# Rescheduling the window write-backs, one block permutation, the distance and mask steps, and the second half of the query normalisation across Sync, Scalar and Vector

A Trainium2 kernel in raw Bass, reviewed for correctness before it was run.

## The reference

~~~python
import numpy as np
import jax
import jax.numpy as jnp
def _softmax(x, axis=-1):
    return jax.nn.softmax(x, axis=axis)
def _gelu(x):
    return jax.nn.gelu(x, approximate=True)
def _silu(x):
    return jax.nn.silu(x)
def _sigmoid(x):
    return jax.nn.sigmoid(x)
def _layernorm(x, axis=-1, eps=1e-05):
    m = jnp.mean(x, axis=axis, keepdims=True)
    v = jnp.var(x, axis=axis, keepdims=True)
    return (x - m) / jnp.sqrt(v + eps)
def _scatter_add(tgt, idx, src, axis=0):
    return tgt.at[idx].add(src)
def _segment_sum(src, seg, n):
    return jax.ops.segment_sum(src, seg, n)
kernel_name = 'mk_cond_resid_d4_seqx_r8_c07b4d'
def setup_inputs(seed: int=0):
    np.random.seed(seed)
    _w = jnp.asarray
    def _rec_inputs():
        import jax
        import jax.numpy as jnp
        _rk = jax.random.key(seed)
        x = -7.109e-05 + 0.9999 * jax.random.normal(jax.random.fold_in(_rk, 1), (32, 32, 256), jnp.float32)
        _lenS = 32 - jax.random.randint(jax.random.fold_in(_rk, 7), (32,), 0, max(1, 32 // 4) + 1, jnp.int32)
        _lenS2 = 32 - jax.random.randint(jax.random.fold_in(_rk, 8), (32,), 0, max(1, 32 // 4) + 1, jnp.int32)
        itok_B_1_198 = jax.random.randint(jax.random.fold_in(_rk, 11), (32,), 1, 199, jnp.int32)
        itok_B_0_6 = jax.random.randint(jax.random.fold_in(_rk, 12), (32,), 0, 7, jnp.int32)
        itok_Bx257_0_4111 = jax.random.randint(jax.random.fold_in(_rk, 13), (32, 257), 0, 514, jnp.int32)
        itok_B_37_3939 = jax.random.randint(jax.random.fold_in(_rk, 14), (32,), 37, 3940, jnp.int32)
        itok_B_0_15 = jax.random.randint(jax.random.fold_in(_rk, 15), (32,), 0, 16, jnp.int32)
        return (x, itok_B_1_198, itok_B_0_6, itok_Bx257_0_4111, itok_B_37_3939, itok_B_0_15)
    x, itok_B_1_198, itok_B_0_6, itok_Bx257_0_4111, itok_B_37_3939, itok_B_0_15 = _rec_inputs()
    def _L0_cond_setup():
        import jax, jax.numpy as jnp
        import numpy as np
        B, C, T = (128, 32, 256)
        S, D = (200, 32)
        key = jax.random.key(seed)
        k1, k2, k3 = jax.random.split(key, 3)
        x = jax.random.normal(k1, (B, C, T), dtype=jnp.float32)
        conditions = jax.random.randint(k2, (B,), 0, S, dtype=jnp.int64)
        weights = jax.random.normal(k3, (S, C, D), dtype=jnp.float32) / jnp.sqrt(jnp.float32(C))
        return {'x': x, 'conditions': conditions, 'weights': weights}
    _L0_cond_all = _L0_cond_setup()
    _L0_cond_in = {k: v for k, v in _L0_cond_all.items() if k in ('weights',)}
    del _L0_cond_all
    def _L1_cond_setup():
        import jax, jax.numpy as jnp
        import numpy as np
        B, T, D_IN, D_OUT = (16, 256, 256, 256)
        N_ADAPTERS, RANK = (8, 16)
        key = jax.random.key(seed)
        k_x, k_w, k_a, k_b, k_s, k_idx = jax.random.split(key, 6)
        x = jax.random.normal(k_x, (B, T, D_IN), dtype=jnp.float32)
        W = jax.random.normal(k_w, (D_OUT, D_IN), dtype=jnp.float32) * (1.0 / np.sqrt(D_IN))
        A = jax.random.normal(k_a, (N_ADAPTERS, RANK, D_IN), dtype=jnp.float32) * 0.02
        Bm = jax.random.normal(k_b, (N_ADAPTERS, D_OUT, RANK), dtype=jnp.float32) * 0.02
        scalings = jnp.ones((N_ADAPTERS,), dtype=jnp.float32)
        adapter_idx = jax.random.randint(k_idx, (B,), 0, N_ADAPTERS, dtype=jnp.int32)
        return {'x': x, 'W': W, 'A': A, 'Bm': Bm, 'scalings': scalings, 'adapter_idx': adapter_idx}
    _L1_cond_all = _L1_cond_setup()
    _L1_cond_in = {k: v for k, v in _L1_cond_all.items() if k in ('W', 'A', 'Bm', 'scalings')}
    del _L1_cond_all
    def _L2_cond_setup():
        import jax, jax.numpy as jnp
        import numpy as np
        H, G, HD = (8, 4, 32)
        GSZ = H // G
        BLOCK = 16
        WINDOW = 128
        SCALE = 256.0 ** (-0.5)
        EPS = 1e-06
        THETA = 10000.0
        B, T, D = (16, 4, 256)
        NBLK = 257
        def _rms(x, scale):
            var = jnp.mean(x * x, axis=-1, keepdims=True)
            return x * jax.lax.rsqrt(var + EPS) * (1.0 + scale)
        def _rope(x, pos):
            half = HD // 2
            inv = 1.0 / THETA ** (jnp.arange(half, dtype=jnp.float32) / half)
            ang = pos[:, :, None].astype(jnp.float32) * inv
            cos = jnp.cos(ang)[:, None, :, :]
            sin = jnp.sin(ang)[:, None, :, :]
            x1, x2 = (x[..., :half], x[..., half:])
            return jnp.concatenate([x1 * cos - x2 * sin, x2 * cos + x1 * sin], axis=-1)
        key = jax.random.key(seed)
        ks = jax.random.split(key, 10)
        inv_d = 1.0 / np.sqrt(D)
        return {'x': jax.random.normal(ks[0], (B, T, D), jnp.float32), 'Wq': jax.random.normal(ks[1], (H * HD, D), jnp.float32) * inv_d, 'Wk': jax.random.normal(ks[2], (G * HD, D), jnp.float32) * inv_d, 'Wv': jax.random.normal(ks[3], (G * HD, D), jnp.float32) * inv_d, 'Wo': jax.random.normal(ks[4], (D, H * HD), jnp.float32) * inv_d, 'q_norm_scale': jax.random.normal(ks[5], (HD,), jnp.float32) * 0.02, 'k_norm_scale': jax.random.normal(ks[6], (HD,), jnp.float32) * 0.02, 'k_blocks': jax.random.normal(ks[7], (B * NBLK, G, BLOCK, HD), jnp.float32), 'v_blocks': jax.random.normal(ks[8], (B * NBLK, G, BLOCK, HD), jnp.float32), 'block_tables': jnp.arange(B * NBLK, dtype=jnp.int32).reshape(B, NBLK), 'kv_lens': jax.random.randint(ks[9], (B,), 0, 512, dtype=jnp.int32)}
    _L2_cond_all = _L2_cond_setup()
    _L2_cond_in = {k: v for k, v in _L2_cond_all.items() if k in ('Wq', 'Wk', 'Wv', 'Wo', 'q_norm_scale', 'k_norm_scale', 'k_blocks', 'v_blocks')}
    del _L2_cond_all
    def _L3_cond_setup():
        import jax, jax.numpy as jnp
        import numpy as np
        key = jax.random.key(seed)
        k1, k2, k3, k4 = jax.random.split(key, 4)
        B, S, IN, OUT, E = (64, 32, 256, 256, 16)
        bound = 1.0 / np.sqrt(IN)
        x = jax.random.normal(k1, (B, S, IN), dtype=jnp.float32)
        idx = jax.random.randint(k2, (B,), 0, E, dtype=jnp.int64)
        W = jax.random.uniform(k3, (E, IN, OUT), dtype=jnp.float32, minval=-bound, maxval=bound)
        b = jnp.full((E, OUT), 0.1, dtype=jnp.float32)
        return {'x': x, 'id': idx, 'W': W, 'b': b}
    _L3_cond_all = _L3_cond_setup()
    _L3_cond_in = {k: v for k, v in _L3_cond_all.items() if k in ('W', 'b')}
    del _L3_cond_all
    return {'x': x, 'itok_B_1_198': itok_B_1_198, 'itok_B_0_6': itok_B_0_6, 'itok_Bx257_0_4111': itok_Bx257_0_4111, 'itok_B_37_3939': itok_B_37_3939, 'itok_B_0_15': itok_B_0_15, 'L0_cond_weights': _L0_cond_in['weights'], 'L1_cond_W': _L1_cond_in['W'], 'L1_cond_A': _L1_cond_in['A'], 'L1_cond_Bm': _L1_cond_in['Bm'], 'L1_cond_scalings': _L1_cond_in['scalings'], 'L2_cond_Wq': _L2_cond_in['Wq'], 'L2_cond_Wk': _L2_cond_in['Wk'], 'L2_cond_Wv': _L2_cond_in['Wv'], 'L2_cond_Wo': _L2_cond_in['Wo'], 'L2_cond_q_norm_scale': _L2_cond_in['q_norm_scale'], 'L2_cond_k_norm_scale': _L2_cond_in['k_norm_scale'], 'L2_cond_k_blocks': _L2_cond_in['k_blocks'], 'L2_cond_v_blocks': _L2_cond_in['v_blocks'], 'L3_cond_W': _L3_cond_in['W'], 'L3_cond_b': _L3_cond_in['b']}
def reference(x, itok_B_1_198, itok_B_0_6, itok_Bx257_0_4111, itok_B_37_3939, itok_B_0_15, L0_cond_weights, L1_cond_W, L1_cond_A, L1_cond_Bm, L1_cond_scalings, L2_cond_Wq, L2_cond_Wk, L2_cond_Wv, L2_cond_Wo, L2_cond_q_norm_scale, L2_cond_k_norm_scale, L2_cond_k_blocks, L2_cond_v_blocks, L3_cond_W, L3_cond_b):
    import jax
    import jax.numpy as jnp
    def _L0_cond_ref(x, conditions, weights):
        import jax, jax.numpy as jnp
        import numpy as np
        B, C, T = (128, 32, 256)
        S, D = (200, 32)
        w = weights[conditions]
        return jnp.einsum('bct,bcd->bdt', x, w)
    def _L1_cond_ref(x, W, A, Bm, scalings, adapter_idx):
        import jax, jax.numpy as jnp
        import numpy as np
        B, T, D_IN, D_OUT = (16, 256, 256, 256)
        N_ADAPTERS, RANK = (8, 16)
        H = jnp.einsum('btd,od->bto', x, W)
        A_b = A[adapter_idx]
        B_b = Bm[adapter_idx]
        s_b = scalings[adapter_idx]
        xa = jnp.einsum('btd,brd->btr', x, A_b)
        delta = jnp.einsum('btr,bor->bto', xa, B_b)
        delta = jax.lax.stop_gradient(delta * s_b[:, None, None])
        return H + delta
    def _L2_cond_ref(x, Wq, Wk, Wv, Wo, q_norm_scale, k_norm_scale, k_blocks, v_blocks, block_tables, kv_lens):
        import jax, jax.numpy as jnp
        import numpy as np
        H, G, HD = (8, 4, 32)
        GSZ = H // G
        BLOCK = 16
        WINDOW = 128
        SCALE = 256.0 ** (-0.5)
        EPS = 1e-06
        THETA = 10000.0
        B, T, D = (16, 4, 256)
        NBLK = 257
        def _rms(x, scale):
            var = jnp.mean(x * x, axis=-1, keepdims=True)
            return x * jax.lax.rsqrt(var + EPS) * (1.0 + scale)
        def _rope(x, pos):
            half = HD // 2
            inv = 1.0 / THETA ** (jnp.arange(half, dtype=jnp.float32) / half)
            ang = pos[:, :, None].astype(jnp.float32) * inv
            cos = jnp.cos(ang)[:, None, :, :]
            sin = jnp.sin(ang)[:, None, :, :]
            x1, x2 = (x[..., :half], x[..., half:])
            return jnp.concatenate([x1 * cos - x2 * sin, x2 * cos + x1 * sin], axis=-1)
        Bx, Tx, _ = x.shape
        q = jnp.einsum('btd,od->bto', x, Wq).reshape(Bx, Tx, H, HD).transpose(0, 2, 1, 3)
        k = jnp.einsum('btd,od->bto', x, Wk).reshape(Bx, Tx, G, HD).transpose(0, 2, 1, 3)
        v = jnp.einsum('btd,od->bto', x, Wv).reshape(Bx, Tx, G, HD).transpose(0, 2, 1, 3)
        q = _rms(q, q_norm_scale)
        k = _rms(k, k_norm_scale)
        pos = kv_lens[:, None] + jnp.arange(Tx, dtype=jnp.int32)
        q = _rope(q, pos)
        k = _rope(k, pos)
        slot = pos // BLOCK
        off = pos % BLOCK
        blk = jnp.take_along_axis(block_tables, slot, axis=1)
        k_blocks = k_blocks.at[blk, :, off, :].set(k.transpose(0, 2, 1, 3))
        v_blocks = v_blocks.at[blk, :, off, :].set(v.transpose(0, 2, 1, 3))
        k_all = k_blocks[block_tables].transpose(0, 2, 1, 3, 4).reshape(Bx, G, -1, HD)
        v_all = v_blocks[block_tables].transpose(0, 2, 1, 3, 4).reshape(Bx, G, -1, HD)
        S = k_all.shape[2]
        qg = q.reshape(Bx, G, GSZ, Tx, HD)
        scores = jnp.einsum('bghtd,bgsd->bghts', qg, k_all) * SCALE
        kpos = jnp.arange(S, dtype=jnp.int32)
        allowed = (kpos[None, None, :] <= pos[:, :, None]) & (kpos[None, None, :] > pos[:, :, None] - WINDOW)
        scores = jnp.where(allowed[:, None, None, :, :], scores, -jnp.inf)
        p = jax.nn.softmax(scores, axis=-1)
        o = jnp.einsum('bghts,bgsd->bghtd', p, v_all).reshape(Bx, H, Tx, HD)
        o = o.transpose(0, 2, 1, 3).reshape(Bx, Tx, H * HD)
        return jnp.einsum('bto,do->btd', o, Wo)
    def _L3_cond_ref(x, id, W, b):
        import jax, jax.numpy as jnp
        import numpy as np
        Wg = W[id]
        bg = b[id]
        out = jnp.einsum('bsi,bio->bso', x, Wg) + bg[:, None, :]
        return out
    x = x + _L0_cond_ref(x, itok_B_1_198, L0_cond_weights)
    x = x + _L1_cond_ref(x, L1_cond_W, L1_cond_A, L1_cond_Bm, L1_cond_scalings, itok_B_0_6)
    x = x + _L2_cond_ref(x, L2_cond_Wq, L2_cond_Wk, L2_cond_Wv, L2_cond_Wo, L2_cond_q_norm_scale, L2_cond_k_norm_scale, L2_cond_k_blocks, L2_cond_v_blocks, itok_Bx257_0_4111, itok_B_37_3939)
    x = x + _L3_cond_ref(x, itok_B_0_15, L3_cond_W, L3_cond_b)
    return x
_drawn_inputs = setup_inputs
def setup_inputs(seed=0):
    import zlib
    import numpy as np
    out = dict(_drawn_inputs(seed))
    spreads = {'L1_cond_scalings': (1.0, 0.6), 'L3_cond_b': (0.10000000149011612, 0.6)}
    factors = {'L1_cond_A': 3.232,
     'L1_cond_Bm': 3.229,
     'L2_cond_Wk': 65.17,
     'L2_cond_q_norm_scale': 8.0,
     'L2_cond_k_norm_scale': 200.0,
     'L2_cond_k_blocks': 4.153}
    for name, (base, spread) in spreads.items():
        noise = np.random.default_rng([zlib.crc32(name.encode()), seed]).standard_normal(out[name].shape)
        drawn = base * np.exp(spread * noise) if base else spread * noise
        out[name] = jnp.asarray(drawn.astype(out[name].dtype))
    for name, factor in factors.items():
        out[name] = (out[name] * factor).astype(out[name].dtype)
    return out
~~~

## The kernel before

This version passed the check below.

Parts that the change does not touch are left out, as marked.

~~~python
from contextlib import ExitStack
import numpy as np
import concourse.bass as bass
from concourse import mybir
from concourse.alu_op_type import AluOpType as ALU
ACT = mybir.ActivationFunctionType
AX = mybir.AxisListType
F32 = mybir.dt.float32
BF16 = mybir.dt.bfloat16
I32 = mybir.dt.int32
P = 128
B, T, D = 32, 32, 256
KC = D // P
B4 = P // T
NT = B // B4
H, G, HD = 8, 4, 32
GS = H // G
KV = G * HD
BLOCK, WINDOW, NBLK = 16, 128, 257
SLOTS = 257
NPOOL = 16 * NBLK
SCALE = float(D) ** -0.5
EPS = 1e-6
THETA = 10000.0
ADAPTERS, RANK = 8, 16
EXPERTS = 16
NCOND = 200
KEYS = 160
KB = KEYS - P
WB = 11
WROWS = WB * BLOCK
SEQ_U = 11
UNITS = [(0, 11), (11, 11), (22, 10)]
NW = 3
NWI = B * NW
NEW0 = 0
WIN0 = NEW0 + B * T
NROWS = WIN0 + B * WROWS
BIG = 1e30
TURN, PV, TAIL = 6, 7, 12
AHEAD = 8
TWO_PI_HI = 6.28125
TWO_PI_MID = 0.0019350051879882812
TWO_PI_LO = 2 * np.pi - TWO_PI_HI - TWO_PI_MID
ROUND = 12582912.0
PI_SAFE = 3.1415925
EARLY = ("unit_seq", "unit_blk", "unit_row", "wr_seq", "wr_blk", "wr_row", "in_tile", "quad", "inv")
LATE = ("ident",)
# ... lines 49 to 84 left out
def program(nc, x, cond, adapter_idx, table, kv_lens, expert_ids, W0, W1, A1, B1, s1, Wq, Wk, Wv, Wo, q_norm, k_norm,
# ... lines 86 to 88 left out
    def sb(name, shape, dt=F32):
        return ctx.enter_context(nc.sbuf_tensor(name, shape, dt))
    def sem(name):
        return ctx.enter_context(nc.semaphore(name))
    with ctx:
        mix_rows = nc.dram_tensor("mix_rows", [B * T, T], F32).ap()
        kv_rows = nc.dram_tensor("kv_rows", [NROWS, 2 * KV], F32).ap()
        cst = sb("cst", [P, cols.width])
        def C(name, parts=P, a=0, b=None):
            lo, hi = cols.at[name]
            return cst[0:parts, lo + a:(hi if b is None else lo + b)]
        ident = C("ident")
        ones = sb("ones", [P, P])
# ... lines 102 to 108 left out
        AT = sb("AT", [P, KC, P])
        BT = sb("BT", [P, D])
# ... lines 111 to 170 left out
        VBD = xin[:, 0:4, :].rearrange("p n c -> p (n c)").rearrange("p (g b c) -> p g b c", g=2, b=B4)
        kvB = lambda g, c: kvB_own[:, g, c] if g < NT // 2 else xin[:, g, c]
        KT = sb("KT", [P, 2, B4, KEYS])
        QBD = sb("QBD", [P, 2, B4, G, GS * T])
        S = sb("S", [P, 2, 2, KEYS])
# ... lines 176 to 180 left out
        PTA = sb("PTA", [P, 3, 2, P])
        PTB = sb("PTB", [P, 2, 2, P])
        oT = sb("oT", [P, 2, B4, GS, T])
        x3T = sb("x3T", [P, 2, KC, P])
        NE = 4
# ... lines 186 to 193 left out
        bank = [ctx.enter_context(nc.psum_tensor(f"bank{i}", [P, 512], F32)) for i in range(8)]
# ... lines 195 to 204 left out
        s_perm = [sem(f"blocks_permuted{i}") for i in range(6)]
        s_winw = [sem(f"window_written{i}") for i in range(6)]
        s_neww = sem("new_rows_written")
        s_diag, s_brd, s_inr, s_cnt, s_val, s_nrow, s_rowf, s_rowT, s_rowi = (
            sem(n) for n in ("diagonals_ready", "blocks_broadcast", "writers_ready", "overwrites_counted", "valid_ready",
                             "new_row_found", "key_rows_ready", "key_rows_turned", "key_rows_int"))
        s_wt, s_wtA, s_wtD = sem("weights_turned"), sem("weights_kept_act"), sem("weights_kept_dve")
        s_mix = sem("mix_ready")
        s_l0, s_x1A, s_x1D = sem("mix_done"), sem("x1_kept_act"), sem("x1_kept_dve")
        s_xa, s_xas, s_l1, s_x2 = sem("down_done"), sem("down_kept"), sem("layer1_done"), sem("x2_kept")
        s_am = sem("adapter_mask_ready")
        s_kvp, s_kvk, s_qp, s_qk = sem("kv_projected"), sem("kv_kept"), sem("q_projected"), sem("q_kept")
        s_an, s_tr, s_rt = sem("angles_ready"), sem("trig_ready"), sem("rotation_ready")
        s_sqr, s_ss, s_rt2, s_nstep, s_rot2, s_kready, s_qready = (
            sem(n) for n in ("squares_ready", "sums_ready", "roots_ready", "norm_step", "rotated_half", "k_ready", "q_ready"))
        s_hi, s_dist, s_mask = sem("middles_ready"), sem("distances_ready"), sem("masks_ready")
        dist = lambda g: pr[:, g % 2, g // 2 % 2, :, :]
        s_kvA = [sem(f"kvA_loaded{i}") for i in range(B)]
        s_kvB = [sem(f"kvB_loaded{i}") for i in range(NT)]
        s_kt, s_kta, s_ktb, s_qt = sem("k_turned"), sem("kA_kept"), sem("kB_kept"), sem("q_kept_diagonal")
        s_qz, s_vbd = sem("q_diagonal_zeroed"), sem("v_diagonal_ready")
        s_sc, s_mx, s_nb, s_exp, s_ri, s_pn = (sem(n) for n in (
            "scores_ready", "max_ready", "bias_ready", "exp_ready", "inverse_ready", "probs_ready"))
        s_pt, s_pts, s_pv, s_ot = sem("probs_turned"), sem("probs_kept"), sem("pv_done"), sem("o_kept")
        s_wo, s_x3, s_l3, s_res = sem("wo_done"), sem("x3_kept"), sem("layer3_done"), sem("result_ready")
        s_we = [sem(f"expert_loaded{i}") for i in range(NE)]
        s_be = [sem(f"expert_bias_loaded{i}") for i in range(2)]
        s_out = [sem(f"output_written{i}") for i in range(2)]
        k_heads = lambda h: kvn[:, 4 * h:4 * h + 4, 0:KV].rearrange("p n (h e) -> p n h e", e=HD)
        q_heads = lambda h: qn[:, 4 * h:4 * h + 4, :].rearrange("p n (h e) -> p n h e", e=HD)
        of_half = lambda t, h: t[:, 4 * h:4 * h + 4, :].rearrange("p n (h e) -> p n h e", e=HD)
        k_sq, k_sin = (lambda h: of_half(ksq, h)), (lambda h: of_half(ksn, h))
        q_sq, q_cos, q_sin = (lambda h: of_half(qsq, h)), (lambda h: of_half(qcs, h)), (lambda h: of_half(qsn, h))
        table_of = lambda j, k, h, nh: rot[:, j, k, 4 * h:4 * h + 4, :].unsqueeze(2).broadcast_to([P, 4, nh, HD])
        turned = lambda m: m // B4 * (B4 + 1) + m % B4 + 2
        block = ctx.enter_context(nc.Block())
        pool_k = k_blocks.rearrange("n g o d -> n (g o d)")
        pool_v = v_blocks.rearrange("n g o d -> n (g o d)")
        LOADS = [(u, kv) for u in range(3) for kv in range(2)]
        def permutation(i):
            n = UNITS[LOADS[i][0]][1] * WB
            return (blk_src[i][0:n, :].rearrange("p (g o d) -> p g o d", g=G, o=BLOCK),
                    blk_dst[i][0:n, :].rearrange("p (o g d) -> p g o d", o=BLOCK, g=G))
        out_rows = out.rearrange("b t d -> (b t) d").rearrange("(n p) d -> n p d", p=P)
        @block.sync
        def _(sp):
            sp.dma_start(cond_i[:, :], cond.unsqueeze(1)).then_inc(s_cond, 16)
            sp.dma_start(lens_i[:, 0:B], kv_lens.partition_broadcast(P)).then_inc(s_lens, 16)
            sp.dma_start(cst[:, 0:cols.early], consts[:, 0:cols.early]).then_inc(s_cst0, 16)
            sp.dma_start(nat[:, :, 0, :], W1.rearrange("(c p) d -> p c d", p=P)).then_inc(s_w1, 16)
            for j in range(2):
                sp.dma_start(xin[:, 4 * j:4 * j + 4, :],
                             x.rearrange("b c t -> (b c) t").rearrange("(n p) t -> p n t", p=P)[:, 4 * j:4 * j + 4, :]) \
                    .then_inc(s_x, 16)
            sp.wait_ge(s_mixg, 16)
            sp.dma_start(mix_rows.rearrange("(b c) d -> b (c d)", c=T), mixg).then_inc(s_mixs, 16)
            sp.wait_ge(s_mixs, 16)
            sp.dma_start(mixw[:, :, :], mix_rows.rearrange("(n p) d -> p n d", p=P)).then_inc(s_mixw, 16)
            sp.dma_start(nat[:, 0, 2, :], Wk).then_inc(s_kvw, 16)
            sp.dma_start(nat[:, 1, 2, :], Wv).then_inc(s_kvw, 16)
            sp.dma_start(nat[:, :, 1, :], Wq.rearrange("(c p) d -> p c d", p=P)).then_inc(s_qw, 16)
            for i in (2, 3, 0, 5, 4, 1):
                u, kv = LOADS[i]
                b0, nb_ = UNITS[u]
                n = nb_ * WB
                sp.wait_ge(s_perm[i], 1)
                r0 = WIN0 + b0 * WROWS
                dst = kv_rows[r0:r0 + n * BLOCK, kv * KV:(kv + 1) * KV].rearrange("(p o) c -> p o c", o=BLOCK)
                sp.dma_start(dst, blk_dst[i][0:n, :].rearrange("p (o c) -> p o c", o=BLOCK)).then_inc(s_winw[i], 16)
            for h in range(2):
                sp.wait_ge(s_kready, h + 1)
                r0 = NEW0 + 4 * h * P
                sp.dma_start(kv_rows[r0:r0 + 4 * P, :].rearrange("(j p) c -> p j c", p=P),
                             kvn[:, 4 * h:4 * h + 4, :]).then_inc(s_neww, 16)
            sp.wait_ge(s_ids, 16)
            sp.wait_ge(s_winw[3], 16)
            def expert(b):
                g = b // B4
                if b >= NE:
                    sp.wait_ge(s_l3, (b - NE) // B4 + 1)
                if g >= 2 and b % B4 == 0:
                    sp.wait_ge(s_res, g - 1)
                e = sp.value_load(ids_i[0:1, b:b + 1], min_val=0, max_val=EXPERTS - 1)
                sp.dma_start(We[:, b % NE, :, :], W3[bass.ds(e, 1), :, :].rearrange("e (c p) o -> p (e c) o", p=P)) \
                    .then_inc(s_we[b % NE], 16)
                sp.dma_start(be[T * (b % B4):T * (b % B4) + T, g % 2, :],
                             b3[bass.ds(e, 1), :].rearrange("e o -> (e o)").partition_broadcast(T)).then_inc(s_be[g % 2], 16)
            for b in range(NE):
                expert(b)
            nxt = NE
            for g in range(NT):
                while nxt < B and (nxt - NE) // B4 <= g and not (nxt % B4 == 0 and nxt // B4 - 1 > g):
                    expert(nxt)
                    nxt += 1
                sp.wait_ge(s_res, g + 1)
                sp.dma_start(out_rows[g], res[:, g % 2, :]).then_inc(s_out[g % 2], 16)
            assert nxt == B
            for j in range(2):
                sp.wait_ge(s_out[j], 16 * NT // 2)
        @block.gpsimd
        def _(pool):
            pool.memset(ones[:, :], 1.0).then_inc(s_set, 1)
            pool.memset(lens_i[:, B:B + 1], 0).then_inc(s_set, 1)
            pool.memset(eps[:, :], EPS).then_inc(s_set, 1)
            pool.wait_ge(s_cond, 16)
            pool.indirect_dma_start(out=mixg, out_offset=None, in_=W0.rearrange("s c d -> s (c d)"),
                                    in_offset=bass.IndirectOffsetOnAxis(ap=cond_i[:, :], axis=0)).then_inc(s_mixg, 16)
            pool.wait_ge(s_tidx, 1)
            table_1 = table.rearrange("b s -> (b s)").unsqueeze(1)
            for u in range(4):
                n = UNITS[u][1] * WB if u < 3 else NWI
                pool.indirect_dma_start(out=tab_i[0:n, u:u + 1], out_offset=None, in_=table_1,
                                        in_offset=bass.IndirectOffsetOnAxis(ap=tidx_i[0:n, u:u + 1], axis=0)).then_inc(s_tab, 16)
            pool.wait_ge(s_wo_l, 16)
            for oc in range(KC):
                pool.tensor_copy(wo_s[:, oc, :].rearrange("p (s g d) -> p g s d", s=GS, g=G),
                                 nat[:, oc, 3, :].rearrange("p (g s d) -> p g s d", g=G, s=GS)).then_inc(s_wop, 1)
            pool.wait_ge(s_tab, 64)
            def load_blocks(i):
                u, kv = LOADS[i]
                n = UNITS[u][1] * WB
                pool.indirect_dma_start(out=blk_src[i][0:n, :], out_offset=None, in_=(pool_k, pool_v)[kv],
                                        in_offset=bass.IndirectOffsetOnAxis(ap=tab_i[0:n, u:u + 1], axis=0)).then_inc(s_bl[i], 16)
# ... lines 328 to 374 left out
        def _(act):
            act.dma_start(cst[:, cols.early:], consts[:, cols.early:]).then_inc(s_cst, 16)
            act.dma_start(natA[:, :], A1.rearrange("n r d -> (n r) d")).then_inc(s_ab, 16)
            for oc in range(KC):
                act.dma_start(natB[:, oc, :].rearrange("p (n r) -> p n r", r=RANK),
                              B1[:, oc * P:(oc + 1) * P, :].rearrange("n o r -> o n r")).then_inc(s_ab, 16)
            act.dma_start(adp_i[:, :], adapter_idx.partition_broadcast(P)).then_inc(s_adp, 16)
            act.dma_start(scal[:, :], s1.unsqueeze(1).broadcast_to([ADAPTERS, RANK])).then_inc(s_scal, 16)
            for j, w in enumerate((q_norm, k_norm)):
                act.dma_start(ns[:, j, 0, :], w.partition_broadcast(P)).then_inc(s_norms, 16)
            act.dma_start(ids_i[:, :], expert_ids.unsqueeze(0)).then_inc(s_ids, 16)
            act.dma_start(nat[:, :, 3, :], Wo.rearrange("(c p) d -> p c d", p=P)).then_inc(s_wo_l, 16)
            def keep_weights(nth, src, dst):
                act.wait_ge(s_wt, nth)
                act.copy(dst[:, :, :], bank[src][:, :].rearrange("p (c o) -> p c o", c=2)).then_inc(s_wtA, 1)
            keep_weights(1, 0, W1T)
            for h in range(2):
                act.wait_ge(s_l0, 2 * h + 1)
                act.copy(x1T[:, 0, 512 * h:512 * h + 512], bank[(5, 0)[h]][:, :]).then_inc(s_x1A, 1)
            keep_weights(3, 4, WoT)
            for i in (2, 3):
                src, dst = permutation(i)
                act.wait_ge(s_bl[i], 16)
                act.copy(dst, src).then_inc(s_perm[i], 1)
            keep_weights(4, 2, WkvT)
            def distances(g):
                if g == 0:
                    act.wait_ge(s_hi, 1)
                if g >= 4:
                    act.wait_ge(s_mask, g - 3)
                for j in range(B4):
                    act.activation(dist(g)[:, j, :], C("iota"), ACT.Square, bias=hi[:, B4 * g + j:B4 * g + j + 1]) \
                        .then_inc(s_dist, 1)
            act.wait_ge(s_an, 1)
            act.activation(trig[:, :, :, :], ang[:, :, :, :], ACT.Sin).then_inc(s_tr, 1)
            act.wait_ge(s_set, 3)
            act.activation(warm[:, 0:1], eps[:, 0:1], ACT.Sqrt)
            act.wait_ge(s_cst0, 16)
            act.wait_ge(s_cst, 16)
            distances(0)
            distances(1)
            act.wait_ge(s_perm[5], 1)
            for t in range(NT // 2):
                act.wait_ge(s_kvp, t + 1)
                b_ = bank[1 + t][:, :].rearrange("p (j c) -> p j c", j=2)
                act.copy(kvn[:, 2 * t:2 * t + 2, :], b_).then_inc(s_kvk, 1)
                act.activation(ksq[:, 2 * t:2 * t + 2, :], b_[:, :, 0:KV], ACT.Square).then_inc(s_kvk, 1)
                if t % 2:
                    h = t // 2
                    act.wait_ge(s_ss, h + 1)
                    act.activation(rstdk[:, 4 * h:4 * h + 4, :], ssk[:, 4 * h:4 * h + 4, :], ACT.Sqrt,
                                   bias=eps[:, 0:1], scale=1.0 / HD).then_inc(s_rt2, 1)
                    distances(2 + h)
            act.wait_ge(s_perm[0], 1)
            act.wait_ge(s_perm[1], 1)
            act.wait_ge(s_winw[4], 16)
            for t in range(NT // 2):
                act.wait_ge(s_qp, t + 1)
                b_ = bank[(5, 6, 0, 7)[t]][:, :].rearrange("p (j c) -> p j c", j=2)
                act.copy(qn[:, 2 * t:2 * t + 2, :], b_).then_inc(s_qk, 1)
                act.activation(qsq[:, 2 * t:2 * t + 2, :], b_, ACT.Square).then_inc(s_qk, 1)
                if t % 2:
                    h = t // 2
                    act.wait_ge(s_ss, h + 3)
                    act.activation(rstd[:, 4 * h:4 * h + 4, :], ssq[:, 4 * h:4 * h + 4, :], ACT.Sqrt,
                                   bias=eps[:, 0:1], scale=1.0 / HD).then_inc(s_rt2, 1)
                    if h == 0:
                        distances(4)
                        distances(5)
            distances(6)
            distances(7)
            act.activation(warm[:, 1:2], eps[:, 0:1], ACT.Exp)
            def keep_q(g):
                act.wait_ge(s_kt, 2 * g + 2)
                if g >= 2:
                    act.wait_ge(s_sc, B4 * (g - 1))
                act.copy(KT[:, g % 2, :, P:KEYS], bank[2][:, 0:P].rearrange("p (b r) -> p b r", b=B4)).then_inc(s_ktb, 1)
                if g == 0:
                    act.wait_ge(s_qz, 1)
                for k in range(G):
                    q = slice(HD * k, HD * k + HD)
                    act.copy(QBD[q, g % 2, :, k, :].rearrange("p b (s t) -> p s b t", s=GS),
                             bank[2][q, P:P + 2 * P].rearrange("p (s b t) -> p s b t", s=GS, b=B4)).then_inc(s_qt, 1)
            def keep_probs(seq):
                g, j = divmod(seq, B4 + 1)
                act.wait_ge(s_pt, seq + 1)
                if j == 0:
                    if g >= 2:
                        act.wait_ge(s_pv, B4 * (g - 1))
                    dst = PTB[:, g % 2, :, :]
                else:
                    m = B4 * g + j - 1
                    if m >= 3:
                        act.wait_ge(s_pv, m - 2)
                    dst = PTA[:, m % 3, :, :]
                act.copy(dst, bank[5 + seq % 2][:, 0:2 * P].rearrange("p (u r) -> p u r", u=2)).then_inc(s_pts, 1)
            keep_q(0)
            for n in range(B + TURN):
                if n < B:
                    act.wait_ge(s_mx, 2 * n + 2)
                    if n >= 2 * B4:
                        m = n - 2 * B4
                        act.wait_ge(s_pt, turned(m))
                        act.wait_ge(s_pb, m + 1)
                    for u in range(2):
                        act.activation(pr[:, n // B4 % 2, u, n % B4, :], S[:, n % 2, u, :], ACT.Exp,
                                       bias=nb[:, n % 4, u:u + 1], scale=-1.0,
                                       accum_out=rs[:, n % 8, u:u + 1]).then_inc(s_exp, 1)
                if n % B4 == 1 and n // B4 + 1 < NT:
                    keep_q(n // B4 + 1)
                m = n - TURN
                if m >= 0:
                    if m % B4 == 0:
                        keep_probs(turned(m) - 2)
                    keep_probs(turned(m) - 1)
        @block.vector
        def _(dve):
            ix = [0]
            def step(ins):
                ix[0] += 1
                ins.then_inc(s_ix, 1)
                dve.wait_ge(s_ix, ix[0])
            tt, ts, stt, cp = dve.tensor_tensor, dve.tensor_scalar, dve.scalar_tensor_tensor, dve.tensor_copy
            dve.wait_ge(s_lens, 16)
            dve.wait_ge(s_set, 3)
            step(cp(lens[:, :], lens_i[:, :]))
            step(ts(first[:, :], lens[:, :], float(WINDOW - 1), 0.0, ALU.subtract, ALU.max))
            step(cp(first_i[:, :], first[:, :]))
            ts(slot_i[:, 0, :], first_i[:, :], 4, None, ALU.arith_shift_right)
            ts(slot_i[:, 1, :], first_i[:, :], 15, None, ALU.bitwise_and)
            ts(slot_i[:, 2, :], lens_i[:, :], 4, None, ALU.arith_shift_right)
            step(ts(slot_i[:, 3, :], lens_i[:, :], 15, None, ALU.bitwise_and))
# ... lines 507 to 541 left out
            dve.sem_inc(s_an, 1)
            def masks(g):
                dve.wait_ge(s_dist, B4 * (g + 1))
                ts(mask[:, B4 * g:B4 * g + B4, :], dist(g), (WINDOW / 2) ** 2, -BIG, ALU.is_ge, ALU.mult).then_inc(s_mask, 1)
# ... lines 546 to 562 left out
            ts(amask[:, :], amask[:, :], C("adapter"), scal[:, 0:1], ALU.is_equal, ALU.mult).then_inc(s_am, 1)
            def scale_down(h):
                dve.wait_ge(s_xa, h + 1)
                tt(xaT[:, 512 * h:512 * h + 512].rearrange("p (b t) -> p b t", t=T),
                   bank[2 + h][:, :].rearrange("p (b t) -> p b t", t=T),
                   amask[:, 16 * h:16 * h + 16].unsqueeze(2).broadcast_to([P, 16, T]), ALU.mult).then_inc(s_xas, 1)
            def residual(k):
                oc, h = k % 2, k // 2
                dve.wait_ge(s_l1, k + 1)
                if k == 0:
                    dve.wait_ge(s_x1A, 2)
                    dve.wait_ge(s_x1D, 2)
                tt(x2T[:, oc, 512 * h:512 * h + 512], bank[(4, 5, 6, 0)[k]][:, :],
                   x1T[:, oc, 512 * h:512 * h + 512], ALU.add).then_inc(s_x2, 1)
            def permute(i, source_of):
                src, dst = permutation(i)
                dve.wait_ge(s_bl[i], 16)
                dve.wait_ge(s_perm[source_of], 1)
                cp(dst, src).then_inc(s_perm[i], 1)
            dve.wait_ge(s_tab, 64)
            for u in range(4):
                n = UNITS[u][1] * WB if u < 3 else NWI
                cp(tab[0:n, u:u + 1], tab_i[0:n, u:u + 1]).then_inc(s_ix, 1)
            ix[0] += 4
            dve.wait_ge(s_ix, ix[0])
            for u in range(4):
                n = UNITS[u][1] * WB if u < 3 else NWI
                ts(diag[0:n, u, 0:n], C("ident", n, 0, n), tab[0:n, u:u + 1], None, ALU.mult).then_inc(s_diag, 1)
            for h in range(2):
                dve.wait_ge(s_l0, 2 * h + 2)
                cp(x1T[:, 1, 512 * h:512 * h + 512], bank[(6, 1)[h]][:, :]).then_inc(s_x1D, 1)
            step(tt(sel[0:NWI, 0, 0:B], slot[0:NWI, 3, 0:B], C("wr_seq", NWI), ALU.mult))
            step(dve.tensor_reduce(pick[0:NWI, 4:5], sel[0:NWI, 0, 0:B], AX.X, ALU.add))
            step(ts(wr[0:NWI, 0, :], C("wr_off", NWI), pick[0:NWI, 4:5], None, ALU.subtract))
            step(ts(wr[0:NWI, 1, :], wr[0:NWI, 0, :], 0.0, None, ALU.is_ge))
            step(stt(wr[0:NWI, 2, :], wr[0:NWI, 0, :], float(T - 1), wr[0:NWI, 1, :], ALU.is_le, ALU.mult))
            step(ts(wr[0:NWI, 0, :], wr[0:NWI, 0, :], C("wr_new", NWI), None, ALU.add))
            dve.wait_ge(s_brd, 1)
            stt(later[0:NWI, :], bank[7][0:NWI, B * WB:B * WB + NWI], tab[0:NWI, 3:4], C("later", NWI),
                ALU.is_equal, ALU.mult).then_inc(s_inr, 1)
            ts(hit[0:NWI, :], bank[7][0:NWI, 0:B * WB], tab[0:NWI, 3:4], None, ALU.is_equal).then_inc(s_inr, 1)
            dve.wait_ge(s_am, 1)
            scale_down(0)
            dve.wait_ge(s_cnt, 1)
            step(stt(wr[0:NWI, 1, :], bank[7][0:NWI, 448:448 + BLOCK], 0.0, wr[0:NWI, 2, :], ALU.is_equal, ALU.mult))
            tt(wr[0:NWI, 3, :], wr[0:NWI, 1, :], wr[0:NWI, 0, :], ALU.mult).then_inc(s_val, 1)
            scale_down(1)
            step(tt(sel[0:B, 1, 0:B], slot[0:B, 1, 0:B], C("ident", B, 0, B), ALU.mult))
            step(dve.tensor_reduce(pick[0:B, 5:6], sel[0:B, 1, 0:B], AX.X, ALU.add))
            step(cp(bits_i[0:B, 0:1], pick[0:B, 5:6]))
            for k in (1, 2, 3):
                ts(bits_i[0:B, k:k + 1], bits_i[0:B, 0:1], 1 << k, None, ALU.bitwise_and).then_inc(s_ix, 1)
            ix[0] += 3
            dve.wait_ge(s_ix, ix[0])
            step(ts(bits_i[0:B, 0:1], bits_i[0:B, 0:1], 1, None, ALU.bitwise_and))
            step(cp(bits[0:B, :], bits_i[0:B, :]))
            for k in (1, 2, 3):
                ts(bits[0:B, k:k + 1], bits[0:B, k:k + 1], 1.0 / (1 << k), None, ALU.mult).then_inc(s_ix, 1)
            ix[0] += 3
            dve.wait_ge(s_ix, ix[0])
            residual(0)
            residual(1)
            dve.wait_ge(s_wt, 5)
            for kc in range(KC):
                cp(WqT[:, kc, :, :].rearrange("p s (g d) -> p s g d", g=G),
                   bank[3][:, kc * D:(kc + 1) * D].rearrange("p (g s d) -> p s g d", g=G, s=GS)).then_inc(s_wtD, 1)
            dve.wait_ge(s_nrow, 1)
            step(stt(rows[:, 0, :], bank[7][0:B, 0:WROWS], 0.0, C("win_row", B), ALU.is_equal, ALU.mult))
            step(tt(rows[:, 1, :], rows[:, 0, :], bank[7][0:B, 0:WROWS], ALU.add))
            a, w = 1, WROWS
            for k in (3, 2, 1, 0):
                w -= 1 << k
                step(tt(rows[:, 2, 0:w], rows[:, a, (1 << k):(1 << k) + w], rows[:, a, 0:w], ALU.subtract))
                step(stt(rows[:, 1 - a, 0:w], rows[:, 2, 0:w], bits[0:B, k:k + 1], rows[:, a, 0:w], ALU.mult, ALU.add))
                a = 1 - a
            assert a == 1
            dve.sem_inc(s_rowf, 1)
            permute(5, 3)
            residual(2)
            dve.wait_ge(s_norms, 32)
            step(ts(ns[:, :, 0, :], ns[:, :, 0, :], 1.0, None, ALU.add))
            step(cp(ns[:, :, 1, :], ns[:, :, 0, :]))
            step(ts(ns[:, :, 1, HD // 2:HD], ns[:, :, 1, HD // 2:HD], -1.0, None, ALU.mult))
            dve.wait_ge(s_tr, 1)
            for j in range(2):
                for k in range(2):
                    for hf in range(2):
                        e = slice(HD // 2 * hf, HD // 2 * hf + HD // 2)
                        tt(rot[:, j, k, :, e], trig[:, :, 1 - k, :],
                           ns[:, j, k, e].unsqueeze(1).broadcast_to([P, NT, HD // 2]), ALU.mult).then_inc(s_rt, 1)
            dve.wait_ge(s_rt, 8)
            nstep = [0]
            def nlink(ins):
                nstep[0] += 1
                ins.then_inc(s_nstep, 1)
                dve.wait_ge(s_nstep, nstep[0])
            def norm_rotate(j, h, nh, heads, sq, cosp, sinp, ss, rr, kept, scaled, sin_done, done):
                def sums():
                    dve.wait_ge(s_kvk if j else s_qk, kept)
                    dve.tensor_reduce(ss[:, 4 * h:4 * h + 4, :], sq, AX.X, ALU.add).then_inc(s_ss, 1)
                def scale_cos():
                    dve.wait_ge(s_rt2, h + 1 if j else h + 3)
                    nlink(dve.reciprocal(rr[:, 4 * h:4 * h + 4, :], rr[:, 4 * h:4 * h + 4, :]))
                    tt(heads, heads, rr[:, 4 * h:4 * h + 4, :].unsqueeze(3).broadcast_to([P, 4, nh, HD]), ALU.mult).then_inc(scaled, 1)
                    dve.wait_ge(scaled, h + 1)
                    nlink(tt(cosp, heads, table_of(j, 0, h, nh), ALU.mult))
                    if j == 0:
                        tt(sinp, heads, table_of(0, 1, h, nh), ALU.mult).then_inc(sin_done, 1)
                def add_halves():
                    e0, e1 = slice(0, HD // 2), slice(HD // 2, HD)
                    dve.wait_ge(sin_done, h + 1)
                    tt(heads[:, :, :, e0], cosp[:, :, :, e0], sinp[:, :, :, e1], ALU.add).then_inc(s_nstep, 1)
                    tt(heads[:, :, :, e1], cosp[:, :, :, e1], sinp[:, :, :, e0], ALU.add).then_inc(s_nstep, 1)
                    nstep[0] += 2
                    dve.wait_ge(s_nstep, nstep[0])
                    dve.sem_inc(done, 1)
                return sums, scale_cos, add_halves
            k_part = [norm_rotate(1, h, G, k_heads(h), k_sq(h), k_sq(h), k_sin(h), ssk, rstdk, 4 * h + 4, s_kn, s_ksin, s_kready)
                      for h in range(2)]
            q_part = [norm_rotate(0, h, H, q_heads(h), q_sq(h), q_cos(h), q_sin(h), ssq, rstd, 4 * h + 4, s_qn, s_qsin, s_qready)
                      for h in range(2)]
            SUMS, SCALE_COS, ADD = range(3)
            k_part[0][SUMS]()
            residual(3)
            k_part[0][SCALE_COS]()
            dve.wait_ge(s_rowT, 1)
            ts(rowA[:, :], bank[7][:, 200:200 + B], 1.0, None, ALU.subtract).then_inc(s_rowi, 1)
            for q in range(B4):
                ts(rowB[T * q:T * q + T, :], bank[7][0:KB, 240:240 + B].rearrange("p (n b) -> p n b", b=B4)[:, :, q],
                   1.0, None, ALU.subtract).then_inc(s_rowi, 1)
            k_part[0][ADD]()
            permute(4, 2)
            masks(0)
            masks(1)
            k_part[1][SUMS]()
            masks(2)
            k_part[1][SCALE_COS]()
            k_part[1][ADD]()
            q_part[0][SUMS]()
            masks(3)
            q_part[0][SCALE_COS]()
            q_part[0][ADD]()
            for g in range(NT // 2, NT - 2):
                masks(g)
            q_part[1][SUMS]()
            for g in range(NT - 2, NT):
                masks(g)
            def keep_k(g):
                dve.wait_ge(s_kt, 2 * g + 1)
                if g >= 2:
                    dve.wait_ge(s_sc, B4 * (g - 1))
                cp(KT[:, g % 2, :, 0:P], bank[1][:, :].rearrange("p (b r) -> p b r", b=B4)).then_inc(s_kta, 1)
            keep_k(0)
            dve.wait_ge(s_mask, NT)
            def normalise(n):
                dve.wait_ge(s_exp, 2 * n + 2)
                dve.reciprocal(ri[:, n % 8, :], rs[:, n % 8, :]).then_inc(s_ri, 1)
                dve.wait_ge(s_ri, n + 1)
                for u in range(2):
                    e_ = pr[:, n // B4 % 2, u, n % B4, 0:P]
                    ts(e_, e_, ri[:, n % 8, u:u + 1], None, ALU.mult).then_inc(s_pn, 1)
            for n in range(B + TAIL):
                if n < B:
                    dve.wait_ge(s_sc, n + 1)
                    if n >= 2:
                        dve.wait_ge(s_exp, 2 * n - 2)
                    for u in range(2):
                        dve.tensor_tensor_reduce(S[:, n % 2, u, :], bank[3 + n % 2][:, u * KEYS:(u + 1) * KEYS], mask[:, n, :],
                                                 -SCALE, 3e38, ALU.add, ALU.min, nb[:, n % 4, u:u + 1]).then_inc(s_mx, 1)
                k = n - PV
                if 0 <= k < B and k % B4 == B4 - 1:
                    g = k // B4
                    dve.wait_ge(s_pv, k + 1)
                    if g >= 2:
                        dve.wait_ge(s_wo, g - 1)
                    cp(oT[:, g % 2, :, :, :].rearrange("p b s t -> p b (s t)"),
                       bank[0][:, 0:D].rearrange("p (b c) -> p b c", b=B4)).then_inc(s_ot, 1)
                if 2 <= n < B + 2:
                    normalise(n - 2)
                if n == 0:
                    q_part[1][SCALE_COS]()
                if n == 2:
                    q_part[1][ADD]()
                if n % B4 == 1 and n // B4 + 1 < NT:
                    keep_k(n // B4 + 1)
                k = n - PV - 2
                if 0 <= k < B and k % B4 == B4 - 1:
                    g = k // B4
                    dve.wait_ge(s_wo, g + 1)
                    if g >= 2:
                        dve.wait_ge(s_l3, g - 1)
                    tt(x3T[:, g % 2, :, :], bank[7][:, 0:D].rearrange("p (c r) -> p c r", c=KC),
                       x2T[:, :, g * P:(g + 1) * P], ALU.add).then_inc(s_x3, 1)
                k = n - PV - 4
                if 0 <= k < B and k % B4 == B4 - 1:
                    g = k // B4
                    dve.wait_ge(s_l3, g + 1)
                    dve.wait_ge(s_be[g % 2], 16 * B4 * (g // 2 + 1))
                    if g >= 2:
                        dve.wait_ge(s_out[g % 2], 16 * (g // 2))
                    tt(res[:, g % 2, :], bank[7][:, D:2 * D], be[:, g % 2, :], ALU.add).then_inc(s_res, 1)
        @block.tensor
        def _(pe):
            mm, tr = pe.matmul, pe.transpose
            pe.wait_ge(s_cst, 16)
            def turn_square(j, src, m, waits):
                for s, v in waits:
                    pe.wait_ge(s, v)
                for kc in range(KC):
                    for oc in range(KC):
                        c0 = kc * D + oc * P
                        i_ = tr(bank[j][:, c0:c0 + P], src[:, oc, m, kc * P:(kc + 1) * P], ident)
                i_.then_inc(s_wt, 1)
            turn_square(0, nat, 0, [(s_w1, 16)])
            pe.wait_ge(s_ab, 48)
            for kc in range(KC):
                tr(bank[1][:, kc * P:(kc + 1) * P], natA[:, kc * P:(kc + 1) * P], ident)
            for oc in range(KC):
                i_ = tr(bank[1][:, D + oc * P:D + (oc + 1) * P], natB[:, oc, :], ident)
            i_.then_inc(s_wt, 1)
            for h in range(2):
                pe.wait_ge(s_mix, h + 1)
                pe.wait_ge(s_x, 16 * (h + 1)) if h == 0 else pe.wait_ge(s_x, 32)
                if h == 0:
                    pe.wait_ge(s_x, 32)
                for c in range(KC):
                    if h == 1:
                        pe.wait_ge(*((s_wtA, 1), (s_wtD, 2))[c])
                    for t in range(4):
                        i_ = mm(bank[(5, 6, 0, 1)[2 * h + c]][:, t * P:(t + 1) * P], xin[:, 4 * h + t, c * P:(c + 1) * P],
                                mix[:, 4 * h + t, :], start=True, stop=True)
                    i_.then_inc(s_l0, 1)
            pe.wait_ge(s_wop, KC)
            for s in range(GS):
                for oc in range(KC):
                    c0 = s * D + oc * P
                    i_ = tr(bank[4][:, c0:c0 + P],
                            wo_s[:, oc, s * KV:(s + 1) * KV], ident)
            i_.then_inc(s_wt, 1)
            pe.wait_ge(s_wtD, 2)
            def down(h):
                pe.wait_ge(s_x1A, h + 1)
                pe.wait_ge(s_x1D, h + 1)
                for kc in range(KC):
# ... lines 807 to 969 left out
_INS = ["x", "itok_B_1_198", "itok_B_0_6", "itok_Bx257_0_4111", "itok_B_37_3939", "itok_B_0_15", "L0_cond_weights",
# ... lines 971 to 973 left out
def kernel(**inputs):
# ... lines 975 to 978 left out
    for name in _INS:
        a = np.ascontiguousarray(inputs[name])
        arrays[f"in_{name}"] = a
        args.append(nc.dram_tensor(f"in_{name}", a.shape, mybir.dt.from_np(a.dtype), kind="ExternalInput").ap())
    c = Columns().data
    arrays["in_consts"] = c
    args.append(nc.dram_tensor("in_consts", c.shape, F32, kind="ExternalInput").ap())
    args.append(nc.dram_tensor("out", (B, T, D), F32, kind="ExternalOutput").ap())
    program(nc, *args)
    r = run_bass_kernel_spmd(nc, [arrays], core_ids=[0])
    return r.results[0]["out"]
~~~

## The change

The edit fills idle slots before and at the start of the attention loop without changing any arithmetic. Window write-backs are issued in the order their permutations are expected to finish, and the permutation of load 4 moves up between the first two layer-1 residuals. Scalar computes the last two distance groups before it waits for the query sums, so Vector can run all remaining masks in one block. The normalise-and-rotate step is split into scale, cosine, sine and add pieces, and the second query half is spread over trips 3, 4, 6 and 7 of the attention loop.

~~~diff
--- before.py
+++ after.py
@@ -262,9 +262,9 @@
             sp.dma_start(mixw[:, :, :], mix_rows.rearrange("(n p) d -> p n d", p=P)).then_inc(s_mixw, 16)
             sp.dma_start(nat[:, 0, 2, :], Wk).then_inc(s_kvw, 16)
             sp.dma_start(nat[:, 1, 2, :], Wv).then_inc(s_kvw, 16)
             sp.dma_start(nat[:, :, 1, :], Wq.rearrange("(c p) d -> p c d", p=P)).then_inc(s_qw, 16)
-            for i in (2, 3, 0, 5, 4, 1):
+            for i in (2, 0, 3, 4, 1, 5):
                 u, kv = LOADS[i]
                 b0, nb_ = UNITS[u]
                 n = nb_ * WB
                 sp.wait_ge(s_perm[i], 1)
@@ -434,16 +434,17 @@
                 act.copy(qn[:, 2 * t:2 * t + 2, :], b_).then_inc(s_qk, 1)
                 act.activation(qsq[:, 2 * t:2 * t + 2, :], b_, ACT.Square).then_inc(s_qk, 1)
                 if t % 2:
                     h = t // 2
+                    if h:
+                        distances(6)
+                        distances(7)
                     act.wait_ge(s_ss, h + 3)
                     act.activation(rstd[:, 4 * h:4 * h + 4, :], ssq[:, 4 * h:4 * h + 4, :], ACT.Sqrt,
                                    bias=eps[:, 0:1], scale=1.0 / HD).then_inc(s_rt2, 1)
                     if h == 0:
                         distances(4)
                         distances(5)
-            distances(6)
-            distances(7)
             act.activation(warm[:, 1:2], eps[:, 0:1], ACT.Exp)
             def keep_q(g):
                 act.wait_ge(s_kt, 2 * g + 2)
                 if g >= 2:
@@ -620,8 +621,9 @@
                 ts(bits[0:B, k:k + 1], bits[0:B, k:k + 1], 1.0 / (1 << k), None, ALU.mult).then_inc(s_ix, 1)
             ix[0] += 3
             dve.wait_ge(s_ix, ix[0])
             residual(0)
+            permute(4, 2)
             residual(1)
             dve.wait_ge(s_wt, 5)
             for kc in range(KC):
                 cp(WqT[:, kc, :, :].rearrange("p s (g d) -> p s g d", g=G),
@@ -659,14 +661,16 @@
             def norm_rotate(j, h, nh, heads, sq, cosp, sinp, ss, rr, kept, scaled, sin_done, done):
                 def sums():
                     dve.wait_ge(s_kvk if j else s_qk, kept)
                     dve.tensor_reduce(ss[:, 4 * h:4 * h + 4, :], sq, AX.X, ALU.add).then_inc(s_ss, 1)
-                def scale_cos():
+                def scale():
                     dve.wait_ge(s_rt2, h + 1 if j else h + 3)
                     nlink(dve.reciprocal(rr[:, 4 * h:4 * h + 4, :], rr[:, 4 * h:4 * h + 4, :]))
                     tt(heads, heads, rr[:, 4 * h:4 * h + 4, :].unsqueeze(3).broadcast_to([P, 4, nh, HD]), ALU.mult).then_inc(scaled, 1)
+                def cosines():
                     dve.wait_ge(scaled, h + 1)
                     nlink(tt(cosp, heads, table_of(j, 0, h, nh), ALU.mult))
+                def sines():
                     if j == 0:
                         tt(sinp, heads, table_of(0, 1, h, nh), ALU.mult).then_inc(sin_done, 1)
                 def add_halves():
                     e0, e1 = slice(0, HD // 2), slice(HD // 2, HD)
@@ -675,38 +679,39 @@
                     tt(heads[:, :, :, e1], cosp[:, :, :, e1], sinp[:, :, :, e0], ALU.add).then_inc(s_nstep, 1)
                     nstep[0] += 2
                     dve.wait_ge(s_nstep, nstep[0])
                     dve.sem_inc(done, 1)
-                return sums, scale_cos, add_halves
+                return sums, scale, cosines, sines, add_halves
             k_part = [norm_rotate(1, h, G, k_heads(h), k_sq(h), k_sq(h), k_sin(h), ssk, rstdk, 4 * h + 4, s_kn, s_ksin, s_kready)
                       for h in range(2)]
             q_part = [norm_rotate(0, h, H, q_heads(h), q_sq(h), q_cos(h), q_sin(h), ssq, rstd, 4 * h + 4, s_qn, s_qsin, s_qready)
                       for h in range(2)]
-            SUMS, SCALE_COS, ADD = range(3)
+            SUMS, SCALE, COS, SIN, ADD = range(5)
             k_part[0][SUMS]()
             residual(3)
-            k_part[0][SCALE_COS]()
+            k_part[0][SCALE]()
+            k_part[0][COS]()
             dve.wait_ge(s_rowT, 1)
             ts(rowA[:, :], bank[7][:, 200:200 + B], 1.0, None, ALU.subtract).then_inc(s_rowi, 1)
             for q in range(B4):
                 ts(rowB[T * q:T * q + T, :], bank[7][0:KB, 240:240 + B].rearrange("p (n b) -> p n b", b=B4)[:, :, q],
                    1.0, None, ALU.subtract).then_inc(s_rowi, 1)
             k_part[0][ADD]()
-            permute(4, 2)
             masks(0)
             masks(1)
             k_part[1][SUMS]()
             masks(2)
-            k_part[1][SCALE_COS]()
+            k_part[1][SCALE]()
+            k_part[1][COS]()
             k_part[1][ADD]()
             q_part[0][SUMS]()
             masks(3)
-            q_part[0][SCALE_COS]()
+            q_part[0][SCALE]()
+            q_part[0][COS]()
+            q_part[0][SIN]()
             q_part[0][ADD]()
-            for g in range(NT // 2, NT - 2):
-                masks(g)
             q_part[1][SUMS]()
-            for g in range(NT - 2, NT):
+            for g in range(NT // 2, NT):
                 masks(g)
             def keep_k(g):
                 dve.wait_ge(s_kt, 2 * g + 1)
                 if g >= 2:
@@ -738,12 +743,10 @@
                     cp(oT[:, g % 2, :, :, :].rearrange("p b s t -> p b (s t)"),
                        bank[0][:, 0:D].rearrange("p (b c) -> p b c", b=B4)).then_inc(s_ot, 1)
                 if 2 <= n < B + 2:
                     normalise(n - 2)
-                if n == 0:
-                    q_part[1][SCALE_COS]()
-                if n == 2:
-                    q_part[1][ADD]()
+                if n in (3, 4, 6, 7):
+                    q_part[1][{3: SCALE, 4: COS, 6: SIN, 7: ADD}[n]]()
                 if n % B4 == 1 and n // B4 + 1 < NT:
                     keep_k(n // B4 + 1)
                 k = n - PV - 2
                 if 0 <= k < B and k % B4 == B4 - 1:
~~~

## The check

The check is the build for the chip, then a run in the instruction-level simulator with its race detector on. The run must end, and the outputs must be finite and agree with the reference within bounds. The ways it can end:

A. it passes
B. a data race: two accesses to the same memory (SBUF, PSUM or DRAM) that nothing orders, a PSUM bank conflict among them
C. a semaphore race: a wait that different increments can meet, or an increment or clear that is not ordered with a wait and can change what the wait sees
D. deadlock or hang: instructions wait on each other for ever, whether the build finds the cycle, the simulator stops, or the run times out
E. NaN or inf turns up in an output or on the way
F. wrong values: finite, but they differ from the reference by more than the check allows
G. a read of memory that was never written or still holds another tile's data, or an access out of bounds
H. the build refuses the kernel: no space, an operand or instruction that the hardware rules do not allow, or a check of the builder such as low-precision accumulation
I. the chip stops the program with an error

## The review, before the run

**Window writes and permutations.**
- Sync now waits for permutations 2, 0, 3, 4, 1, 5. Each write still follows its own `s_perm[i]` and increments its own `s_winw[i]`, so no count is shared.
- Scalar makes 2 and 3, and Vector makes 4 and 5. By elimination, the code not shown makes 0 and 1.
- `sp.wait_ge(s_winw[3], 16)` still protects the expert loads explicitly.
- A cycle would need permutation 0 to wait for write 3, or permutation 1 to wait for write 5. No shown line suggests either.

**`permute(4, 2)` moved up.**
- It waits for `s_bl[4]` and `s_perm[2]`. Scalar reaches permutation 2 after `keep_weights(3, 4, WoT)`. That needs `s_wt` 3, which PE posts before the down projection, so nothing there depends on `residual(1)`.
- The remaining dependency is GpSimd issuing load 4. If that issue waited for a later Vector event, Vector would stop here. The issue order is not shown.
- The old `s_winw[4]` also implied that Vector had passed `k_part[0][ADD]`. Scalar does not lose that order. Before its query copies it has waited for `s_ss` 2, posted by `k_part[1][SUMS]`, which comes after that point.
- Old write 4 also followed `s_perm[5]` on Sync. Scalar waits for `s_perm[5]` itself.

**Distances and masks.**
- `distances(6)` needs `s_mask` 3 and `distances(7)` needs `s_mask` 4. Vector runs `masks(0..3)` before `q_part[0][SCALE]`, and `masks(3)` needs only `s_dist` 16 from `distances(3)`.
- Vector's `q_part[1][SUMS]` waits for `s_qk` 8, which Scalar posts at t=3, ahead of both distance calls.
- Scalar then waits for `s_ss` 4, which `q_part[1][SUMS]` supplies before `masks(4..7)`. Those masks need `s_dist` 20 to 32, all issued before the Scalar wait. There is no cycle.
- `dist(g)` has four slots in `pr`. The reuse at g+4 is guarded by `act.wait_ge(s_mask, g - 3)`.
- Exp overwrites `pr` only after `s_mx`, which follows `dve.wait_ge(s_mask, NT)`.

**Split rotation.**
- `scale` links the reciprocal through `s_nstep`, and `cosines` waits for `scaled` at h+1. `sines` runs later on Vector, which has already made that wait.
- `add_halves` waits for `sin_done` at h+1, and the cosine product was waited for by `nlink`. Overwriting `heads` is therefore ordered after both reads.
- Each closure runs once per half. `s_nstep` is still incremented only by Vector, in program order, with `nstep` matching.
- For k, `sines` would do nothing. It is not called, and the sine is still ordered by `s_kn` and `s_ksin`.
- Every shown use of `SCALE_COS` was replaced.

**Second query half in the loop.**
- The scale at n=3 needs `s_rt2` 4, which Scalar posts before its Exp loop.
- `s_qready` reaches 2 at n=7. Half 1 covers tiles 4 to 7, so its first consumer is the turn of group 4. `keep_k(4)` is at n=13.
- The single k bank is released by `keep_k(3)` only at n=9, so PE should not need this half before score 7.
- `qcs` and `qsn` now stay live for five more trips, `rot` for six and `rstd` for three. `KT`, `QBD`, `S`, `PTA`, `PTB`, `oT` and `x3T` have their own allocations.
- The first experts and biases start without waiting for any query, so they could not share query storage in the old version either.
- A key buffer laid over query storage is still possible in the omitted layout. If loads for sequences 8 to 11 waited for `s_qready` 2, `keep_k(2)` at n=5 would deadlock. If they relied on old trip order instead, they would race.

**Numerics and shapes.** Operations, operands and access patterns are the same, and no new uninitialised read appears.

**Least trusted place:** the late query half against the omitted GpSimd load code. The early wait for `s_bl[4]` comes next.

Chances: A 76, B 8, C 1, D 10, E 1, F 1, G 1, H 1, I 1.

Forecast: A

## The result

The version gave wrong values.

~~~text
output 0 (32, 32, 256): relative error 5.009e-01 (under 2e-2 is asked for); farthest at (4, 14, 10): -11.051797866821289 for -4.260982513427734
~~~

## The repair

A later version passed the same check. Against the failing version:

~~~diff
--- before.py
+++ after.py
@@ -679,39 +679,39 @@
                     tt(heads[:, :, :, e1], cosp[:, :, :, e1], sinp[:, :, :, e0], ALU.add).then_inc(s_nstep, 1)
                     nstep[0] += 2
                     dve.wait_ge(s_nstep, nstep[0])
                     dve.sem_inc(done, 1)
                 return sums, scale, cosines, sines, add_halves
             k_part = [norm_rotate(1, h, G, k_heads(h), k_sq(h), k_sq(h), k_sin(h), ssk, rstdk, 4 * h + 4, s_kn, s_ksin, s_kready)
                       for h in range(2)]
             q_part = [norm_rotate(0, h, H, q_heads(h), q_sq(h), q_cos(h), q_sin(h), ssq, rstd, 4 * h + 4, s_qn, s_qsin, s_qready)
                       for h in range(2)]
-            SUMS, SCALE, COS, SIN, ADD = range(5)
+            SUMS, BY_ROOT, COS, SIN, ADD = range(5)
             k_part[0][SUMS]()
             residual(3)
-            k_part[0][SCALE]()
+            k_part[0][BY_ROOT]()
             k_part[0][COS]()
             dve.wait_ge(s_rowT, 1)
             ts(rowA[:, :], bank[7][:, 200:200 + B], 1.0, None, ALU.subtract).then_inc(s_rowi, 1)
             for q in range(B4):
                 ts(rowB[T * q:T * q + T, :], bank[7][0:KB, 240:240 + B].rearrange("p (n b) -> p n b", b=B4)[:, :, q],
                    1.0, None, ALU.subtract).then_inc(s_rowi, 1)
             k_part[0][ADD]()
             masks(0)
             masks(1)
             k_part[1][SUMS]()
             masks(2)
-            k_part[1][SCALE]()
+            k_part[1][BY_ROOT]()
             k_part[1][COS]()
             k_part[1][ADD]()
             q_part[0][SUMS]()
             masks(3)
-            q_part[0][SCALE]()
+            q_part[0][BY_ROOT]()
             q_part[0][COS]()
             q_part[0][SIN]()
             q_part[0][ADD]()
             q_part[1][SUMS]()
             for g in range(NT // 2, NT):
                 masks(g)
             def keep_k(g):
                 dve.wait_ge(s_kt, 2 * g + 1)
                 if g >= 2:
@@ -739,19 +739,19 @@
                     g = k // B4
                     dve.wait_ge(s_pv, k + 1)
                     if g >= 2:
                         dve.wait_ge(s_wo, g - 1)
                     cp(oT[:, g % 2, :, :, :].rearrange("p b s t -> p b (s t)"),
                        bank[0][:, 0:D].rearrange("p (b c) -> p b c", b=B4)).then_inc(s_ot, 1)
                 if 2 <= n < B + 2:
                     normalise(n - 2)
                 if n in (3, 4, 6, 7):
-                    q_part[1][{3: SCALE, 4: COS, 6: SIN, 7: ADD}[n]]()
+                    q_part[1][{3: BY_ROOT, 4: COS, 6: SIN, 7: ADD}[n]]()
                 if n % B4 == 1 and n // B4 + 1 < NT:
                     keep_k(n // B4 + 1)
                 k = n - PV - 2
                 if 0 <= k < B and k % B4 == B4 - 1:
                     g = k // B4
                     dve.wait_ge(s_wo, g + 1)
                     if g >= 2:
                         dve.wait_ge(s_l3, g - 1)
                     tt(x3T[:, g % 2, :, :], bank[7][:, 0:D].rearrange("p (c r) -> p c r", c=KC),
~~~

## Why

The fault is a name collision in the Python that builds the Vector program. The module defines `SCALE = float(D) ** -0.5`. With D = 256 that is 1/16, the softmax scale that the reference also uses (`SCALE = 256.0 ** (-0.5)`).

The change splits the rotation into five closures and names their indices with `SUMS, SCALE, COS, SIN, ADD = range(5)`. This line stands inside the Vector function `def _(dve):`. A name assigned anywhere in a Python function's own body, and not declared `global` or `nonlocal` there, is local to that whole function. From this line on, `SCALE` in that function is the integer 1.

The same function later builds the score step:

`dve.tensor_tensor_reduce(S[:, n % 2, u, :], bank[3 + n % 2][:, u * KEYS:(u + 1) * KEYS], mask[:, n, :], -SCALE, 3e38, ALU.add, ALU.min, nb[:, n % 4, u:u + 1])`

Its immediate was -0.0625 and is now -1. The use comes after the assignment, so Python raises no unbound-name error. The old line `SUMS, SCALE_COS, ADD = range(3)` did not touch the module's name.

The surrounding code shows what the immediate does. The step stores the negated, scaled, masked score in `S`, and the minimum goes to `nb`. Scalar then applies Exp with `scale=-1.0` and `bias=nb[...]`, which is the softmax with its maximum subtracted.

With -1 in place of -1/16, every logit and its maximum are 16 times too large. The probabilities become softmax(16z) instead of softmax(z), far more peaked. This happens for all 32 sequences and both score halves.

Nothing in this becomes infinite. The maximum is taken from the same wrongly scaled values, so the exponent is still at most about zero. A masked key has about +1e30 in `S` instead of about 6e28, and still gives an exponential of zero. The weights sum to one and the output is finite, but it mixes the value rows wrongly. That fits the report: relative error 5.009e-01 against 2e-2, and -11.05 for -4.26 at the farthest element.

The repair is one rename, made everywhere the index is used. The line that cures the fault is `SUMS, BY_ROOT, COS, SIN, ADD = range(5)`. `SCALE` is then no longer local to the Vector function, and `-SCALE` reads the module constant again. The renames in `k_part[0][BY_ROOT]()`, `k_part[1][BY_ROOT]()`, `q_part[0][BY_ROOT]()` and the dictionary `{3: BY_ROOT, 4: COS, 6: SIN, 7: ADD}` only follow from it. Without them those subscripts would receive the float 0.0625.

This is a cure and not a way round the check. The index is still 1, so the same closures run on the same trips.

The repaired version keeps the new write order, the earlier `permute(4, 2)`, the moved distances and masks, and the query pieces on trips 3, 4, 6 and 7. It passes the same check, so none of those moves is the cause.

The evidence does not show the intermediate scores. The share of the error at any one element is therefore not traced.

## On a chip

The harm would be the same on a chip. The wrong immediate is fixed in the instruction when Python builds the program, so the hardware would be given the same over-scaled softmax, and a finite immediate of -1 is in itself no ground for an error report. This rests on the code; no chip run is shown.

## The review in hindsight

The review forecast a pass and gave wrong values 1 in 100. The step that failed is "Operations, operands and access patterns are the same, and no new uninitialised read appears." The text of the score instruction was unchanged, but its immediate was not. The review records no lookup of the value behind the text.

The review did look at the renaming: "Every shown use of `SCALE_COS` was replaced." That checks that the old name is gone. It does not ask whether the new names were already in use.

Three printed lines settle it before any run: `SCALE = float(D) ** -0.5` at module level, `SUMS, SCALE, COS, SIN, ADD = range(5)` inside the Vector function, and `-SCALE` in the `tensor_tensor_reduce` call later in that same function. The last of these lies in the attention loop, outside every changed line. Reading only the changed lines could not reveal it.

The scheduling checks pointed the right way. The repaired version keeps every one of those moves and passes. The place named as least trusted, the late query half against the omitted load code, was not where the fault lay.

## What to carry to other kernels

When a change introduces a name, search the whole enclosing function and the module for that name, including lines the change does not touch. In a program built by Python, a local that shadows a constant can silently change an immediate in an instruction whose text stays the same. A change that looks like pure rescheduling can still alter arithmetic this way. Finite but wrong softmax results, with no race or hang reported, are a reason to recompute each scalar immediate from its binding.
